# A change to a kernel

A Trainium2 kernel in raw Bass. Each change is traced through the code before it is run; then its result is given, and at the end why.

## The inputs

From the reference program:

~~~python
kernel_name = 'mk_seq_preln_d1_jaxref_r4_938cf9'
~~~

The reference program's inputs, by name, type and shape:

~~~text
L0_attn_hidden_states: float32 [8, 512, 512]
L0_attn_wq_a: float32 [384, 512]
L0_attn_q_norm_w: float32 [384]
L0_attn_wq_b: float32 [3072, 384]
L0_attn_wkv_a: float32 [192, 512]
L0_attn_kv_norm_w: float32 [128]
L0_attn_wkv_b: float32 [4096, 128]
L0_attn_wo: float32 [512, 2048]
L0_ffn_gate_w: float32 [512, 1536]
L0_ffn_up_w: float32 [512, 1536]
L0_ffn_down_w: float32 [1536, 512]
L0_ffn_gate_scale: float32 [1536]
L0_ffn_up_scale: float32 [1536]
L0_ffn_down_scale: float32 [512]
~~~

## The kernel

This version passes the check below. Parts that the changes do not touch are left out, as marked.

~~~python
from contextlib import ExitStack
import concourse.bass as bass
import numpy as np
from concourse import mybir
F32 = mybir.dt.float32
F16 = mybir.dt.float16
F8 = mybir.dt.float8e4
I32 = mybir.dt.int32
U16 = mybir.dt.uint16
ALU = mybir.AluOpType
ACT = mybir.ActivationFunctionType
AX_X = mybir.AxisListType.X
P = 128
B, S, H = 8, 512, 512
NH = 16
QL, KL = 384, 128
DN, DR, DV = 128, 64, 128
DQK = DN + DR
FF = 1536
NT = S // P
NK = H // P
NQ = QL // P
# ... lines 23 to 26 left out
XS = 2.0**6
WS = 2.0**8
QS = 2.0**6
KS = 2.0**6
# ... lines 31 to 37 left out
PROJ = 1.0 / (XS * WS)
QDOWN = SQ / (QS * WS)
NA = QL + KL + DR
FC = FF // 2
# ... lines 42 to 56 left out
RSQRT_OPS = 12
RMS_N = RSQRT_OPS + 1
def build(nc, x, w_a, w_pe, w_nope, w_k, w_v, w_o, norm_cols, kv_norm_row, w_ffn,
          gate_scale, up_scale, down_scale, ident_d, cos_d, sin_d, out):
    ctx = ExitStack()
    with ctx:
        def sb(name, shape, dt):
            return ctx.enter_context(nc.sbuf_tensor(name, shape, dt))
        def sem(name):
            return ctx.enter_context(nc.semaphore(name))
        WA = sb("WA", [P, 2, NK, QL + KL + DR], F16)
        WAB = sb("WAB", [P, 2, NH, QL], F16)
        WPE = sb("WPE", [P, 2, NQ, NH * DR], F16)
        WVO = sb("WVO", [P, NH, 2, H], F16)
        WFF = sb("WFF", [P, 3 * NK * FF], F16)
# ... lines 72 to 78 stand in the diff
        usc = sb("usc", [P, NF], F32)
        ncol = sb("ncol", [P, NQ + 1], F32)
        bn = sb("bn", [P, NT, 6], F32)
        mv = sb("mv", [P, NT, 2], F32)
        ss = sb("ss", [P, NT, 2], F32)
        rs_v = sb("rs_v", [P, 8], F32)
        rs_y = sb("rs_y", [P, 8], F32)
        rs_t = sb("rs_t", [P, 8], F32)
        rs_x = sb("rs_x", [P, NT], F32)
        rs_s = sb("rs_s", [P, NT, 2], F32)
# ... lines 89 to 128 left out
        KRAW = carve(o_q, F32, NT, KL + DR)
        KN, KPE = KRAW[:, :, 0:KL], KRAW[:, :, KL:KL + DR]
        KR = carve(o_q + 3072, F32, NT, DR)
        KTR = carve(o_q + 4096, F32, 4, NT * HR)
        KPN = carve(o_q + 6144, F16, NT, 2 * DR)
        KPL = carve(o_q + 7168, F16, NT, 2 * DR)
        KPE2 = carve(o_q + 6144, F16, 2 * NT * 2 * DR)
        KT = carve(take(2048), F16, 2, S)
        KV = carve(take(2048), F16, 2, NT, KL)
        o_kab = take(2048)
        KAB = carve(o_kab, F16, 2, S)
        KA, KB = KAB[:, 0], KAB[:, 1]
        QT = carve(take(6144), F16, 2, NT, NQ, P)
        o_qpe = take(16384)
        QPE = carve(o_qpe, F16, NH, NT, 2 * DR)
        QN = carve(o_qpe + 9728, F32, NT, QL)
# ... lines 145 to 149 left out
        QHL = carve(o_pt + 8192, F16, 2, NT, QL)
# ... lines 151 to 155 left out
        XR = carve(o_xr, F32, NT, H)
# ... lines 157 to 163 left out
        g_pe = carve(o_pt, F32, NQ, NH * DR)
# ... lines 165 to 171 left out
        f_ring = [carve(o + 4 * FC * i, F32, FC) for o in (o_xt, o_xn) for i in range(2)]
# ... lines 173 to 178 left out
        bank = [ctx.enter_context(nc.psum_tensor(f"bank{i}", [P, 512], F32)) for i in range(4, 8)]
        SC = ctx.enter_context(nc.psum_tensor("scores", [P, 4, 512], F32))
        BQ, BC, BO, BT = bank
        OBANK = (BO, BT, BC, BO)
        OBANK_END = (BO, BT, BC, BQ)
        VBANK_END = ((BQ[:, :], BC[:, :]), (SC[:, 0], SC[:, 1]))
        RBANK = (BO[:, :], BT[:, :])
        SETUP_KBANK = (BQ, BT, BC, BO)
        KBANK = (SC[:, 0], SC[:, 1], BQ, BT)
        QBANK = (BQ, BQ, SC[:, 2], SC[:, 3])
        def any_bank(n):
# ... lines 190 to 200 stand in the diff
            "gu", "th", "gt", "ft", "fh", "fl", "dn", "yt", "yo", "yv",
        )}
        f_ld = [sem(f"f_ld{i}") for i in range(2)]
        q1_t = [sem(f"q1_t{i}") for i in range(2)]
        p_t = [[sem(f"p_t{i}{h}") for h in range(2)] for i in range(2)]
        ld_x0 = [sem(f"ld_x0{t}") for t in range(NT)]
        ld_nope = [sem(f"ld_nope{q}") for q in range(4)]
        ld_o = [sem(f"ld_o{q}") for q in range(4)]
        class Chain:
            def __init__(self, eng, name, base):
                self.eng, self.sem, self.base, self.n = eng, s[name], base, 0
            def add(self, ins):
                self.n += 1
                ins.then_inc(self.sem, 1)
            def wait(self):
                self.eng.wait_ge(self.sem, self.base + self.n)
            def link(self, ins):
                self.add(ins)
                self.wait()
        def tile(t):
            return slice(t * P, (t + 1) * P)
# ... lines 222 to 239 left out
        N_A, N_PE, N_AB, N_AB_FIRST = NK, NQ, NH // 4 * NQ, NQ
        N_W = N_A + N_PE + N_AB_FIRST
        SETUP_N = N_W + N_VO_SETUP
        def ab_step(m):
            hq, j = m // NQ, m % NQ
            dst = (BQ, BC, BT)[m][:, :] if m < N_AB_FIRST else SC[:, m % 3, :]
# ... lines 246 to 248 left out
        def vo_step(h):
            return (BC if h == 0 else BT)[:, :], lambda p: WVO[:, h, p, :], ncol[:, NQ:NQ + 1]
        @block.sync
        def _(sp):
            for t in range(NT):
                sp.dma_start(XN[:, t], x[0, tile(t)]).then_inc(ld_x0[t], 16)
            sp.dma_start(ident[:], ident_d).then_inc(s["ld_id"], 16)
            sp.dma_start(g_a, w_a).then_inc(s["ld_a"], 16)
            sp.dma_start(ncol[:], norm_cols).then_inc(s["ld_const"], 16)
            sp.dma_start(cosT[:], cos_d.rearrange("(t p) d -> p t d", p=P)).then_inc(s["ld_const"], 16)
# ... lines 259 to 276 stand in the diff
                if isinstance(i, int):
                    src = QPE[:, i].rearrange("p t d -> p (t d)")
                else:
                    src = QPE.rearrange("p h t d -> p (h t d)")[:, bass.ds(i * (NT * 2 * DR), NT * 2 * DR)]
                sp.sem_inc(s["turn"])
                sp.dma_start_transpose(Q1[:, par, :].rearrange("p (t q) -> p t q", t=NT), src).then_inc(q1_t[par], 16)
            def prob_rows_hi(g, par, half):
                two = slice(2 * half, 2 * half + 2)
                sp.wait_ge(s["ph"], NT * g + 2 * half + 2)
                sp.sem_inc(s["turn"])
                sp.dma_start_transpose(PT[:, par, 0, two].rearrange("p t k q -> p (t k) q"),
                                       PH[:, par, two, :].rearrange("p t k -> p (t k)")).then_inc(p_t[par][half], 16)
            def prob_rows_lo(g, par, half):
                two = slice(2 * half, 2 * half + 2)
                sp.wait_ge(s["pl"], 2 * g + half + 1)
                sp.sem_inc(s["turn"])
                sp.dma_start_transpose(PT[:, par, 1, two].rearrange("p t k q -> p (t k) q"),
                                       PL[:, par, two, :].rearrange("p t k -> p (t k)")).then_inc(p_t[par][half], 16)
# ... lines 295 to 303 left out
            def weight_chunk(c):
                sp.wait_ge(s["f_a"], c - 1)
                sp.wait_ge(s["f_b"], c - 1)
                sp.dma_start(f_ring[f_set(c)], w_ffn[:, c * FC:(c + 1) * FC]).then_inc(f_ld[c % 2], 16)
            def next_input(b):
                sp.wait_ge(s["qkv"], (b + 1) * 2 * NT)
                if isinstance(b, int) and b == 0:
                    sp.wait_ge(s["qpel"], N_ROT)
                for half in range(2):
                    two = slice(2 * half, 2 * half + 2)
                    sp.dma_start(XN[:, two], xb[bass.ds(b + 1, 1), :, two].rearrange("a p t d -> (a p) t d")).then_inc(
                        s["ld_x"], 16)
            def turn_input(b, p, stg):
                sp.wait_ge(s["xs"], (b + 1) * 2 * NT)
                for half in range(2):
                    two = slice(2 * half, 2 * half + 2)
# ... lines 320 to 340 stand in the diff
                base = b * NH
                stg = STG_FIRST if first else STG
                for i in range(NH):
                    if i == 6:
                        sp.wait_ge(s["qpel"], (b + 1) * N_ROT)
# ... lines 346 to 348 left out
                    if i == 0 and not first:
                        sp.wait_ge(s["stored"], b * (16 * NT))
                        sp.dma_start(XR, xb[bass.ds(b, 1)].rearrange("a p t d -> (a p) t d")).then_inc(s["ld_res"], 16)
# ... lines 352 to 359 left out
                sp.wait_ge(s["ctp"], (b + 1) * N_CT)
                sp.dma_start(DSC, down_scale.rearrange("(a d) -> a d", a=1).broadcast_to((P, H))).then_inc(s["ld_dsc"], 16)
                if first:
                    sp.wait_ge(s["qkv"], 2 * 2 * NT)
# ... lines 364 to 376 stand in the diff
                    sp.wait_ge(s["qpel"], (b + 1) * N_ROT + NT)
                    rope_rows(0, 0)
                    rope_rows(1, 1)
                for t in range(NT):
                    if last and t >= 2:
                        sp.wait_ge(s["yv"], t - 1)
                    else:
                        sp.wait_ge(s["yo"], b * NT + t + 1)
# ... lines 385 to 393 stand in the diff
            batch(B - 1, True)
        @block.tensor
        def _(pe):
            def absorbed_weights(m):
                hq, j = ab_step(m)[:2]
                if j == 0:
# ... lines 400 to 407 stand in the diff
                for i in range(4):
                    h = 4 * hq + i
                    r = pe.matmul(dst[:, tile(i)], lhsT=g_nope[:, h, tile(j)], rhs=g_k[:, h, :],
# ... lines 411 to 419 stand in the diff
                pe.matmul(vo_step(h)[0], lhsT=g_v[:, h, :], rhs=g_o[:, h, :], start=True, stop=True).then_inc(s["vo_psum"], 1)
            def x_transposes(u, t, src):
                pe.wait_ge(s["xn"], u * NT + t + 1)
                for k in range(NK):
                    m = pe.transpose(SC[:, t, tile(k)], src[:, t, tile(k)], ident[:])
                m.then_inc(s["xtp"], 1)
            def latent(which, t, setup=False):
                xt = (lambda p, k: XT[:, p, k, tile(t)]) if setup else (lambda p, k: XT1[:, p, t, k, :])
                c0, c1 = (0, QL) if which == "q" else (QL, NA)
                dst = latent_banks(setup)[which][t][:, 0:c1 - c0]
                for k in range(NK):
                    m = mul3(pe, dst, lambda p: xt(p, k), lambda p: WA[:, p, k, c0:c1], k == 0, k == NK - 1)
                m.then_inc(s["qkv"], 1)
            def setup_latents():
                for t in range(NT):
                    pe.wait_ge(s["xth"], t + 1)
                    pe.wait_ge(s["xtl"], t + 1)
# ... lines 437 to 459 stand in the diff
                    m = mul3(pe, dst, lambda p: QT[:, p, t, j, :],
# ... lines 461 to 490 stand in the diff
            def absorb(h, g):
                if not (isinstance(g, int) and g == 0):
                    pe.wait_ge(s["qal"], g)
                if isinstance(h, int):
                    w = lambda p, j: WAB[:, p, h, tile(j)]
                else:
                    w = lambda p, j: WAB[:, p, :, :].rearrange("p h n -> p (h n)")[:, bass.ds(h * QL + j * P, P)]
                for j in range(NQ):
                    m = mul3(pe, BQ[:, :], lambda p: w(p, j), lambda p: QT[:, p, :, j, :], j == 0, j == NQ - 1)
                m.then_inc(s["qap"], 1)
            def scores(b, pair, par):
# ... lines 502 to 504 left out
                for t in range(NT):
                    if not (isinstance(pair, int) and pair == 0 and par == 0):
                        pe.wait_ge(s["ph"], g * NT + (t - NT + 1))
                    elif isinstance(b, int) and b == 0:
                        pe.wait_ge(s["rot4"], t + 1)
# ... lines 510 to 513 left out
                for t in range(NT):
                    dst = SC[:, t, :]
                    pe.matmul(dst, lhsT=Q1[:, par, tile(t)], rhs=KA[:, :], start=False, stop=False)
                    mul3(pe, dst, lambda p: QA[:, par, p, tile(t)], lambda p: KT[:, p, :], False, True).then_inc(s["sp"], 1)
            def values(b, pair, par):
# ... lines 519 to 521 left out
                for half in range(2):
                    pe.wait_ge(p_t[par][half], (b * (NH // 2) + pair + 1) * 32)
# ... lines 524 to 529 left out
            def values_by_halves(b, par, dsts, ready=()):
                for half in range(2):
                    pe.wait_ge(p_t[par][half], (b + 1) * (NH // 2) * 32)
                    if half < len(ready):
                        pe.wait_ge(*ready[half])
                    cols, two = slice(2 * half * P, 2 * half * P + 2 * P), slice(2 * half, 2 * half + 2)
# ... lines 536 to 585 left out
            def head_step(b, pair, par, first=False, ahead=True, weights=False):
# ... lines 587 to 591 left out
                if weights and (pair * 2 + par + 2) % 4 == 0:
                    pe.wait_ge(s["ab_lo"], (pair * 2 + par + 2) // 4 * NQ)
                if ahead:
                    absorb(pair * 2 + par + 2, b * NH + pair * 2 + par + 2)
                if not first:
                    project_out(b, *before(pair, par))
# ... lines 598 to 609 stand in the diff
                for n in range(N_ROT_FFN + 1, N_ROT):
                    rotated_ahead(b, n)
                head_step(b, 0, 1)
                if first:
# ... lines 614 to 627 left out
                lat = (b + 1) * (2 * NT)
                pe.wait_ge(s["xt1"], (b + 1) * 64)
# ... lines 630 to 636 left out
                pe.wait_ge(s["lat"], lat + 1)
# ... lines 638 to 648 left out
                pe.wait_ge(s["lat"], lat + 2)
# ... lines 650 to 654 left out
            def ffn(b, last, first):
# ... lines 656 to 659 left out
                for t in range(NT):
                    if not last:
                        pe.wait_ge(s["lat"], (b + 1) * (2 * NT) + (3, 4, 5, 7)[t])
                    x_transposes(u, t, XN2)
                def first_gate_up():
                    for c0, c1 in ((0, 2 * P), (2 * P, S)):
                        pe.wait_ge(s["xth"], u * NT + c1 // P)
                        pe.wait_ge(s["xtl"], u * NT + c1 // P)
# ... lines 668 to 715 left out
                ffn(b, last, first)
            pe.wait_ge(s["ld_id"], 16)
            for t in range(NT):
                x_transposes(0, t, XN)
# ... lines 720 to 727 stand in the diff
                batch(b, False)
            batch(B - 1, True)
        @block.scalar
        def _(act):
            def absorbed_hi(m):
                act.wait_ge(s["ab_psum"], m + 1)
                _, _, src, dst, scale = ab_step(m)
                act.activation(dst(0), by_head(src), ACT.Copy, scale=scale).then_inc(s["w_hi"], 1)
            def absorbed_copy(m):
                act.wait_ge(s["ab_psum"], m + 1)
                if m >= N_AB_FIRST + 4:
                    act.wait_ge(s["ab_lo"], m - N_AB_FIRST - 3)
                _, _, src, _, scale = ab_step(m)
                act.activation(WST[:, m % 4, :], src, ACT.Copy, scale=scale).then_inc(s["ab_cp"], 1)
            def output_hi(h):
                act.wait_ge(s["vo_psum"], h + 1)
                src, dst, scale = vo_step(h)
                act.activation(dst(0), src, ACT.Copy, scale=scale).then_inc(s["w_hi"], 1)
            def round_chunk(c):
                k, q = c % 2, f_set(c)
                if c == 0:
                    act.wait_ge(s["w_lo"], SETUP_N)
                act.wait_ge(f_ld[k], 16 * (c // 2) + 16)
                if c >= 2:
                    act.wait_ge(s["f_bw"], c - 1)
                act.activation(f_b8[q], f_ring[q], ACT.Copy, scale=0.5, saturate=False).then_inc(s["f_b"], 1)
                act.wait_ge(s["f_a"], c + 1)
                act.activation(WFF[:, c * FC:(c + 1) * FC], f_a8[q], ACT.Copy).then_inc(s["f_aw"], 1)
# ... lines 756 to 758 left out
                act.activation(f_b16[k], f_b8[q], ACT.Copy, scale=2.0).then_inc(s["f_bw"], 1)
            def x_hi(u):
                for t in range(NT):
                    act.wait_ge(s["xtp"], u * NT + t + 1)
                    act.activation(XT[:, 0, :, tile(t)], SC[:, t, :].rearrange("p (k n) -> p k n", k=NK), ACT.Copy,
                                   scale=XS).then_inc(s["xth"], 1)
            def latent(a, i, setup=False):
                which, t = latents_order(setup)[i]
                n, raw = (QL, QN[:, t, :]) if which == "q" else (KL, KRAW[:, t, :])
                src = latent_banks(setup)[which][t]
                act.wait_ge(s["qkv"], a * (2 * NT) + (i + 1))
                if not (setup and i == 0):
                    act.wait_ge(s["ssq"], a * (2 * NT) + i)
                col = 0 if which == "q" else 1
# ... lines 773 to 829 stand in the diff
                act.wait_ge(s["qap"], g + 1)
                act.activation(QA[:, par, 0, :], BQ[:, :], ACT.Copy, scale=QDOWN).then_inc(s["qah"], 1)
            def probs(g, par, first):
                for t in range(NT):
# ... lines 834 to 836 left out
                    act.activation(P32[:, t, :], SC[:, t, :], ACT.Exp, scale=EXP_SCALE, bias=shift[:, t:t + 1],
                                   accum_out=esum[:, par, t:t + 1]).then_inc(s["ex"], 1)
                    act.activation(PH[:, par, t, :], SC[:, t, :], ACT.Exp, scale=EXP_SCALE,
# ... lines 840 to 884 left out
            def ffn(b, last, first):
                def tanh(c):
                    par = c % 2
                    act.wait_ge(s["gu"], 2 * (b * NF + c) + 1)
                    act.activation(TH[:, par, :], GBANK(c)[:, :], ACT.Tanh, scale=gsc[:, c:c + 1]).then_inc(s["th"], 1)
# ... lines 890 to 924 left out
            for j in range(N_PE):
                act.activation(WPE[:, 0, j, :], g_pe[:, j, :], ACT.Copy,
                               scale=ncol[:, j:j + 1]).then_inc(s["w_hi"], 1)
# ... lines 928 to 936 left out
        def _(dve):
            def split_lo(dst, src, scale, hi):
                return dve.scalar_tensor_tensor(out=dst, in0=src, scalar=scale, in1=hi, op0=ALU.mult, op1=ALU.subtract)
# ... lines 940 to 989 left out
            def layer_norm(dst, src, u):
                for t in range(NT):
                    dve.tensor_scalar(dst[:, t, :], src[:, t, :], mv[:, t, 0:1], rs_y[:, t:t + 1], ALU.subtract,
                                      ALU.mult).then_inc(s["xn"], 1)
            def x_lo(u):
                for t in range(NT):
                    dve.wait_ge(s["xth"], u * NT + t + 1)
                    split_lo(XT[:, 1, :, tile(t)], SC[:, t, :].rearrange("p (k n) -> p k n", k=NK), XS,
                             XT[:, 0, :, tile(t)]).then_inc(s["xtl"], 1)
# ... lines 999 to 1027 left out
            def latents_norm(a, part):
                first, end = ((0, 4), (4, 8), (8, RSQRT_OPS))[part]
                if first == 0:
                    dve.wait_ge(s["ssq"], (a + 1) * 2 * NT)
                ch = Chain(dve, "rms_chain", (a - 1) * RMS_N + first)
                rsqrt(ch, ss[:, :, :], 2 * NT, EPS_RMS, range(first, end))
                if end == RSQRT_OPS:
                    ch.link(dve.tensor_scalar(rs_s[:, :, :], rs_y[:, :].rearrange("p (t c) -> p t c", c=2), QS * PROJ,
                                              None, ALU.mult))
                    assert first + ch.n == RMS_N
# ... lines 1038 to 1070 stand in the diff
                if n >= 2:
                    dve.wait_ge(s["rot"], a * 2 * N_ROT + 2 * n - 2)
                pair = src.rearrange("p (h d two) -> p h d two", d=HR, two=2)
                for m, tab in enumerate((cosT, sinT)):
                    r = dve.tensor_tensor(
                        TRG[:, n % 2, m].rearrange("p (h d two) -> p h d two", d=HR, two=2), pair,
                        tab[:, t, :].unsqueeze(1).unsqueeze(3).broadcast_to((P, NH // 2, HR, 2)), ALU.mult)
                r.then_inc(s["rot4"], 1)
            def rot_lo(a, n):
                half, t = n // NT, n % NT
                heads = slice(half * 8, half * 8 + 8)
                dve.wait_ge(s["qpeh"], a * N_ROT + n + 1)
# ... lines 1083 to 1093 stand in the diff
                _, _, src, dst, scale = ab_step(m)
# ... lines 1095 to 1118 stand in the diff
                output_lo(1)
                rot_products(0, NT, RBANK[0])
                rot_lo(0, NT)
            def qa_lo(g, par):
                dve.wait_ge(s["qah"], g + 1)
                split_lo(QA[:, par, 1, :], BQ[:, :], QDOWN, QA[:, par, 0, :]).then_inc(s["qal"], 1)
            def maxima(g):
                for t in range(NT):
                    dve.wait_ge(s["sp"], NT * g + t + 1)
                    dve.tensor_reduce(mx[:, t:t + 1], SC[:, t, :], AX_X, ALU.max).then_inc(s["mxr"], 1)
# ... lines 1129 to 1131 left out
            def sums_of_head(g, par):
                dve.wait_ge(s["ex"], NT * g + NT)
                dve.tensor_scalar(dsum[:], esum[:, par, :], KS * VS * CS, None, ALU.mult).then_inc(s["den"], 1)
                dve.wait_ge(s["den"], g + 1)
                dve.reciprocal(rden[:], dsum[:]).then_inc(s["rden"], 1)
            def context(n, cols, src=BC):
                dve.wait_ge(s["ctp"], n + 1)
                dve.tensor_scalar(CT[:, 0, cols], src[:, cols], CS, None, ALU.mult).then_inc(s["cth"], 1)
                dve.wait_ge(s["cth"], n + 1)
                split_lo(CT[:, 1, cols], src[:, cols], CS, CT[:, 0, cols]).then_inc(s["ctl"], 1)
            def add_out(g, t, banks=OBANK):
# ... lines 1143 to 1145 left out
                dve.scalar_tensor_tensor(out=XR[:, t, :], in0=banks[t][:, :], scalar=rden[:, t:t + 1],
                                         in1=XR[:, t, :], op0=ALU.mult, op1=ALU.add).then_inc(s["outr"], 1)
            def head_step(i, b, par, ahead=True, chunks=(), part=None, weights=False):
# ... lines 1149 to 1158 left out
                if i == 1:
                    dve.wait_ge(s["ld_res"], b * NH + 16)
# ... lines 1161 to 1223 left out
            def ffn(b, last, first):
                def tile_step(c):
                    n, par = b * NF + c, c % 2
                    dve.wait_ge(s["th"], n + 1)
                    dve.scalar_tensor_tensor(out=GT[:, par, :], in0=TH[:, par, :], scalar=1.0, in1=GBANK(c)[:, :],
                                             op0=ALU.add, op1=ALU.mult).then_inc(s["gt"], 1)
# ... lines 1230 to 1233 left out
                    dve.scalar_tensor_tensor(out=FT[:, par, :], in0=UBANK(c)[:, :], scalar=usc[:, c:c + 1],
                                             in1=GT[:, par, :], op0=ALU.mult, op1=ALU.mult).then_inc(s["ft"], 1)
# ... lines 1236 to 1258 left out
                for t in range(NT):
                    dve.wait_ge(s["dn"], b * (NF - 1 + NT) + NF - 1 + t + 1)
                    dve.scalar_tensor_tensor(out=YT[:, t], in0=SC[:, t, :], scalar=1.0 / FS, in1=DSC, op0=ALU.mult,
                                             op1=ALU.mult).then_inc(s["yt"], 1)
                if last:
                    for t in range(2, NT):
                        dve.wait_ge(s["yt"], b * NT + t + 1)
                        dve.tensor_tensor(XR[:, t, :], XR[:, t, :], YT[:, t], ALU.add).then_inc(s["yv"], 1)
# ... lines 1267 to 1279 left out
            cc = Chain(dve, "c_cols", 0)
            cc.add(dve.tensor_scalar(ncol[:, 0:NQ], ncol[:, 0:NQ], WS, None, ALU.mult))
            cc.add(dve.tensor_scalar(ncol[:, NQ:NQ + 1], ncol[:, NQ:NQ + 1], VS, None, ALU.mult))
            cc.add(dve.scalar_tensor_tensor(out=usc[:], in0=usc[:], scalar=FS / (2 * XS * XS), in1=gsc[:],
                                            op0=ALU.mult, op1=ALU.mult))
            cc.wait()
# ... lines 1286 to 1293 stand in the diff
                batch(b, False)
            batch(B - 1, True)
        @block.gpsimd
        def _(pool):
            def rotate(a, n):
                pool.wait_ge(s["rot4"], a * N_ROT + n + 1)
                if n >= 2:
                    pool.wait_ge(s["qpel"], a * N_ROT + n - 1)
                rq = rot_buf(a, n).rearrange("p (n two) -> p n two", two=2)
                by_cos, by_sin = (TRG[:, n % 2, m].rearrange("p (n two) -> p n two", two=2) for m in range(2))
                pool.tensor_tensor(rq[:, :, 0], by_cos[:, :, 0], by_sin[:, :, 1], ALU.subtract).then_inc(s["rot"], 1)
                pool.tensor_tensor(rq[:, :, 1], by_sin[:, :, 0], by_cos[:, :, 1], ALU.add).then_inc(s["rot"], 1)
            def keys_rotate(a):
                pool.wait_ge(s["lat"], (a + 1) * 2 * NT)
# ... lines 1308 to 1317 left out
                pool.sem_inc(s["kr"], 1)
            def keys_rotated_lo(a):
                pool.wait_ge(s["kph"], a * 2 + 2)
                twice = lambda v: v.unsqueeze(2).broadcast_to((P, NT, 2, DR))
                pool.tensor_tensor(KPL.rearrange("p t (two d) -> p t two d", two=2), twice(KR), twice(KPN[:, :, 0:DR]),
                                   ALU.subtract).then_inc(s["kpl"], 1)
            def head(g, par):
                for half in range(2):
                    two = slice(2 * half, 2 * half + 2)
                    pool.wait_ge(s["ex"], NT * g + 2 * half + 2)
                    pool.wait_ge(s["ph"], NT * g + 2 * half + 2)
# ... lines 1329 to 1335 left out
            def absorbed_halves(m):
                pool.wait_ge(s["ab_cp"], m - N_AB_FIRST + 1)
                _, _, _, dst, _ = ab_step(m)
                pool.tensor_copy(dst(0), by_head(WST[:, m % 4, :])).then_inc(s["ab_hi"], 1)
                pool.wait_ge(s["ab_hi"], m - N_AB_FIRST + 1)
                pool.tensor_tensor(dst(1), by_head(WST[:, m % 4, :]), dst(0), ALU.subtract).then_inc(s["ab_lo"], 1)
            def next_norm(b, t, stg):
                n = b * 2 * NT + 2 * t
                if t == 0:
                    pool.wait_ge(s["ln1_chain"], (b + 1) * 22)
                    pool.sem_inc(s["turn"])
                pool.tensor_scalar(XN[:, t, :], XN[:, t, :], mv[:, t, 0:1], rs_x[:, t:t + 1], ALU.subtract,
                                   ALU.mult).then_inc(s["x32"], 1)
                pool.wait_ge(s["x32"], b * NT + t + 1)
                pool.sem_inc(s["turn"])
                pool.tensor_copy(stg[:, 0, t, :], XN[:, t, :]).then_inc(s["xs"], 1)
                pool.wait_ge(s["xs"], n + 1)
                pool.tensor_tensor(stg[:, 1, t, :], XN[:, t, :], stg[:, 0, t, :], ALU.subtract).then_inc(s["xs"], 1)
            def attention(b, last, first):
                base = b * NH
                if first:
                    pool.wait_ge(s["ab_lo"], 7)
# ... lines 1358 to 1373 left out
            def ffn(b, last, first):
                if not last:
                    keys_rotate(b + 1)
                for c in range(NF):
# ... lines 1378 to 1385 left out
                    if 0 <= n < N_ROT_FFN and not last:
                        rotate(b + 1, n)
                for t in range(2 if last else NT):
                    pool.wait_ge(s["yt"], b * NT + t + 1)
                    pool.tensor_tensor(XR[:, t, :], XR[:, t, :], YT[:, t], ALU.add).then_inc(s["yo"], 1)
            def batch(b, last, first=False):
                attention(b, last, first)
                ffn(b, last, first)
# ... lines 1394 to 1406 stand in the diff
            batch(0, False, first=True)
            with pool.Fori(1, B - 1) as b:
                batch(b, False)
            batch(B - 1, True)
def _tables():
    inv = 1.0 / 10000.0 ** (np.arange(0, DR, 2, dtype=np.float32) / DR)
    f = np.outer(np.arange(S, dtype=np.float32), inv)
    return {
        "ident": np.eye(P, dtype=np.float32),
# ... lines 1416 to 1452 left out
~~~

## The check

Each version is built for the chip and then run in the instruction-level simulator with its race detector on. The run must end, and the outputs must be finite and agree with the reference within bounds. A version can fail by a data race, a semaphore race, a deadlock, NaN or inf, wrong values, a read of memory that it has not written, or a refusal by the build. The simulator fills memory that was never written with NaN and refuses most reads of bytes that still belong to an earlier tile.

## Change 1, to the kernel above

~~~diff
--- before.py
+++ after.py
@@ -72,7 +72,6 @@
         W3 = WFF[:, :].rearrange("p (c w k f) -> p c w k f", c=NF, w=3, k=NK)
         WG, WU, WD = W3[:, :, 0], W3[:, :, 1], WFF[:, :].rearrange("p (c w d) -> p c w d", c=NF, w=3)[:, :, 2]
         ident = sb("ident", [P, P], F32)
-        ident16 = sb("ident16", [P, P], F16)
         cosT = sb("cosT", [P, NT, HR], F32)
         sinT = sb("sinT", [P, NT, HR], F32)
         gsc = sb("gsc", [P, NF], F32)
@@ -190,11 +189,11 @@
             return SC[:, n, :] if n < 4 else bank[n - 4][:, :]
         s = {n: sem(n) for n in (
             "ld_id", "ld_const", "ld_a", "ld_pe", "ld_k", "ld_v", "ld_x", "ld_res", "ld_dsc",
-            "stored", "turn", "c_id16", "c_cols", "k_scaled", "ab_psum", "vo_psum", "w_hi", "w_lo", "ab_cp", "ab_hi", "ab_lo",
+            "stored", "turn", "c_cols", "k_scaled", "ab_psum", "vo_psum", "w_hi", "w_lo", "ab_cp", "ab_hi", "ab_lo",
             "f_a", "f_aw", "f_b", "f_bw", "f_clip", "f_diff", "f_free",
             "ln_chain", "set_chain", "rms_chain", "k_chain",
-            "ln1_chain", "x32", "xs", "xt1", "xn", "xtp", "xth", "xtl", "qkv", "ssq", "qn", "kn", "qtp", "ktp", "qth", "qtl",
-            "kth", "ktl", "kvh", "kvl", "qsh", "qsl", "qt_t", "kt_t", "kr", "kph", "kpl", "kpp", "ka", "kb",
+            "ln1_chain", "x32", "xs", "xt1", "xn", "xtp", "xth", "xtl", "qkv", "ssq",
+            "kvh", "kvl", "qsh", "qsl", "qt_t", "kt_t", "kr", "kph", "kpl",
             "qpp", "rot4", "rot", "qpeh", "qpel",
             "lat", "qap", "qah", "qal", "mxr", "shift",
             "sp", "ex", "ph", "pl", "den", "rden", "ctp", "cth", "ctl", "outp", "outr",
@@ -259,18 +258,15 @@
             sp.dma_start(sinT[:], sin_d.rearrange("(t p) d -> p t d", p=P)).then_inc(s["ld_const"], 16)
             sp.dma_start(gsc[:], gate_scale).then_inc(s["ld_const"], 16)
             sp.dma_start(usc[:], up_scale).then_inc(s["ld_const"], 16)
-            sp.dma_start(g_pe, w_pe).then_inc(s["ld_pe"], 16)
             sp.dma_start(g_kn, kv_norm_row.broadcast_to((P, KL))).then_inc(s["ld_k"], 16)
             sp.dma_start(g_k, w_k).then_inc(s["ld_k"], 16)
+            sp.dma_start(g_pe, w_pe).then_inc(s["ld_pe"], 16)
             for q in range(4):
                 sp.dma_start(g_nope[:, 4 * q:4 * q + 4], w_nope[:, 4 * q:4 * q + 4]).then_inc(ld_nope[q], 16)
             sp.dma_start(g_v, w_v).then_inc(s["ld_v"], 16)
-            for q in range(4):
+            def output_matrix(q):
                 sp.dma_start(g_o[:, 4 * q:4 * q + 4], w_o[:, 4 * q:4 * q + 4]).then_inc(ld_o[q], 16)
-            sp.dma_start(XR, x[0].rearrange("(t p) d -> p t d", p=P)).then_inc(s["ld_res"], 16)
-            sp.wait_ge(s["qkv"], 2 * NT)
-            for c in range(2):
-                sp.dma_start(f_ring[c], w_ffn[:, c * FC:(c + 1) * FC]).then_inc(f_ld[c], 16)
+            output_matrix(0)
             xb = x.rearrange("b (t p) d -> b p t d", p=P)
             ob = out.rearrange("b (t p) d -> b p t d", p=P)
             def rope_rows(i, par):
@@ -320,21 +316,21 @@
                     sp.sem_inc(s["turn"])
                     sp.dma_start_transpose(XT1[:, p, two].rearrange("p t k q -> p (t k) q"),
                                            stg[:, p, two, :].rearrange("p t h -> p (t h)")).then_inc(s["xt1"], 16)
-            def query_rows(b, half):
+            def query_rows(a, half):
                 two = slice(2 * half, 2 * half + 2)
                 for p, made in enumerate(("qsh", "qsl")):
-                    sp.wait_ge(s[made], b * NT + 2 * half + 2)
+                    sp.wait_ge(s[made], a * NT + 2 * half + 2)
                     sp.sem_inc(s["turn"])
                     sp.dma_start_transpose(QT[:, p, two].rearrange("p t k q -> p (t k) q"),
                                            QHL[:, p, two, :].rearrange("p t n -> p (t n)")).then_inc(s["qt_t"], 16)
-            def key_rows(b):
-                sp.wait_ge(s["kvh"], b + 2)
-                sp.wait_ge(s["kvl"], b + 2)
+            def key_rows(a):
+                sp.wait_ge(s["kvh"], a + 1)
+                sp.wait_ge(s["kvl"], a + 1)
                 sp.sem_inc(s["turn"])
                 sp.dma_start_transpose(KT.rearrange("p a (t q) -> p (a t) q", t=NT),
                                        KV.rearrange("p a t k -> p (a t k)")).then_inc(s["kt_t"], 16)
-                sp.wait_ge(s["kph"], b * 2 + 4)
-                sp.wait_ge(s["kpl"], b + 2)
+                sp.wait_ge(s["kph"], a * 2 + 2)
+                sp.wait_ge(s["kpl"], a + 1)
                 sp.sem_inc(s["turn"])
                 sp.dma_start_transpose(KAB.rearrange("p a (t q) -> p (a t) q", t=NT), KPE2).then_inc(s["kt_t"], 16)
             def batch(b, last, first=False):
@@ -364,13 +360,13 @@
                     for c in range(NC_HEADS, NC_HEADS + 4):
                         weight_chunk(c)
                 if not last:
-                    query_rows(b, 0)
+                    query_rows(b + 1, 0)
                     if first:
                         weight_chunk(NC_HEADS + 4)
-                    query_rows(b, 1)
+                    query_rows(b + 1, 1)
                     if first:
                         weight_chunk(NC_HEADS + 5)
-                    key_rows(b)
+                    key_rows(b + 1)
                     if first:
                         for c in range(NC_HEADS + 6, NC_FF):
                             weight_chunk(c)
@@ -385,9 +381,18 @@
                     sp.dma_start(ob[bass.ds(b, 1), :, t].rearrange("a p d -> (a p) d"), XR[:, t]).then_inc(s["stored"], 16)
                 if last:
                     sp.wait_ge(s["stored"], B * 16 * NT)
+            query_rows(0, 0)
+            query_rows(0, 1)
+            output_matrix(1)
+            key_rows(0)
+            sp.dma_start(XR, x[0].rearrange("(t p) d -> p t d", p=P)).then_inc(s["ld_res"], 16)
+            for c in range(2):
+                sp.dma_start(f_ring[c], w_ffn[:, c * FC:(c + 1) * FC]).then_inc(f_ld[c], 16)
             sp.wait_ge(s["qpel"], NT)
             rope_rows(0, 0)
             rope_rows(1, 1)
+            output_matrix(2)
+            output_matrix(3)
             batch(0, False, first=True)
             with sp.Fori(1, B - 1) as b:
                 batch(b, False)
@@ -400,8 +405,10 @@
                     pe.wait_ge(ld_nope[hq], 16)
                 if m < N_AB_FIRST:
                     pe.wait_ge(s["lat"], NT + (1, 3, 3)[m])
-                elif m < N_AB_FIRST + 3:
-                    pe.wait_ge(s["rot4"], m - N_AB_FIRST + 1)
+                elif m < 2 * N_AB_FIRST:
+                    pe.wait_ge(s["lat"], m % 3 + 1)
+                elif m < 3 * N_AB_FIRST:
+                    pe.wait_ge(s["rot4"], m % 3 + 1)
                 else:
                     pe.wait_ge(s["ab_cp"], m - N_AB_FIRST - 2)
                 dst = ab_step(m)[2]
@@ -411,9 +418,9 @@
                                   start=True, stop=True)
                 r.then_inc(s["ab_psum"], 1)
             def output_weights(h):
-                if h == 1:
-                    pe.wait_ge(s["kb"], 1)
-                elif h > 1:
+                if h == 0:
+                    pe.wait_ge(s["ld_v"], 16)
+                if h > 1:
                     pe.wait_ge(s["outr"], (h - 2) * NT + 2)
                 if h % 4 == 0:
                     pe.wait_ge(ld_o[h // 4], 16)
@@ -437,23 +444,6 @@
                     latent("q", t, True)
                 for t in range(NT):
                     latent("k", t, True)
-            def q_transposes(t, dst):
-                pe.wait_ge(s["qn"], t + 1)
-                for j in range(NQ):
-                    m = pe.transpose(dst[:, tile(j)], QN[:, t, tile(j)], ident[:])
-                m.then_inc(s["qtp"], 1)
-            def key_transposes():
-                pe.wait_ge(s["kn"], 1)
-                pe.wait_ge(s["qtl"], NT)
-                for t in range(NT):
-                    m = pe.transpose(BO[:, tile(t)], KN[:, t, :], ident[:])
-                m.then_inc(s["ktp"], 1)
-                pe.wait_ge(s["kph"], 2)
-                pe.wait_ge(s["kpl"], 1)
-                for t in range(NT):
-                    pe.transpose(BT[:, 64 * t:64 * t + 64].bitcast(F16), KPN[:, t, :], ident16[:])
-                    m = pe.transpose(BT[:, 256 + 64 * t:320 + 64 * t].bitcast(F16), KPL[:, t, :], ident16[:])
-                m.then_inc(s["kpp"], 1)
             def rotated(a, n, dst):
                 half, t = n // NT, n % NT
                 for j in range(NQ):
@@ -461,30 +451,28 @@
                              lambda p: WPE[:, p, j, half * 512:(half + 1) * 512], j == 0, j == NQ - 1)
                 m.then_inc(s["qpp"], 1)
             def setup_queries_and_keys():
-                absorbed_weights(0)
-                for t in range(NT):
-                    q_transposes(t, SC[:, t, :])
-                absorbed_weights(1)
-                absorbed_weights(2)
+                for m in range(2 * N_AB_FIRST):
+                    absorbed_weights(m)
                 pe.wait_ge(s["w_lo"], N_A + N_PE)
                 for n in range(NT):
-                    pe.wait_ge(s["qtl"], n + 1)
+                    if n % 2 == 0:
+                        pe.wait_ge(s["qt_t"], 32 * (n // 2 + 1))
+                    if n < N_AB_FIRST:
+                        pe.wait_ge(s["ab_cp"], n + 1)
                     rotated(0, n, SC[:, n, :])
                 pe.wait_ge(s["w_lo"], N_W)
-                key_transposes()
                 absorb(0, 0)
-                for m in range(N_AB_FIRST, N_AB_FIRST + 3):
-                    absorbed_weights(m)
+                absorbed_weights(6)
                 output_weights(0)
+                absorbed_weights(7)
                 absorb(1, 1)
                 output_weights(1)
-                for m in range(N_AB_FIRST + 3, N_AB):
+                for m in range(8, N_AB):
                     absorbed_weights(m)
-                pe.wait_ge(s["ktl"], 1)
                 rotated(0, NT, RBANK[0])
             def rotated_ahead(a, n):
                 if n == 0:
-                    pe.wait_ge(s["qt_t"], a * (2 * NT * 8))
+                    pe.wait_ge(s["qt_t"], a * (2 * NT * 8) + 2 * NT * 8)
                 elif n > 1:
                     pe.wait_ge(s["rot4"], a * N_ROT + n - 1)
                 rotated(a, n, RBANK[n % 2])
@@ -598,12 +586,9 @@
             def attention(b, last, first):
                 base = b * NH
                 if first:
-                    pe.wait_ge(s["ka"], 1)
-                    pe.wait_ge(s["kb"], 1)
                     pe.wait_ge(s["w_lo"], SETUP_N)
                     pe.wait_ge(s["ab_cp"], N_AB - N_AB_FIRST)
-                else:
-                    pe.wait_ge(s["kt_t"], b * 32)
+                pe.wait_ge(s["kt_t"], b * 32 + 32)
                 rotated_ahead(b, N_ROT_FFN)
                 scores(b, 0, 0)
                 absorb(2, base + 2)
@@ -720,8 +705,6 @@
             pe.wait_ge(s["w_lo"], N_A)
             setup_latents()
             pe.wait_ge(s["k_scaled"], 1)
-            pe.wait_ge(s["c_id16"], 1)
-            pe.wait_ge(s["ld_v"], 16)
             setup_queries_and_keys()
             batch(0, False, first=True)
             with pe.Fori(1, B - 1) as b:
@@ -773,57 +756,49 @@
                 act.activation(JUNK[:, 0:n], src[:, 0:n], ACT.Square, scale=float(PROJ / np.sqrt(n)),
                                accum_out=ss[:, t, col:col + 1]).then_inc(s["ssq"], 1)
                 act.activation(raw, src[:, 0:QL if which == "q" else KL + DR], ACT.Copy).then_inc(s["lat"], 1)
-            def kv_hi_setup():
-                act.wait_ge(s["kn"], 1)
-                act.activation(KV[:, 0], KN, ACT.Copy, scale=KS).then_inc(s["kvh"], 1)
             def kv_hi(a):
+                if isinstance(a, int) and a == 0:
+                    act.wait_ge(s["set_chain"], 2 * RMS_N)
                 for t in range(NT):
                     m = act.activation(KV[:, 0, t, :], KN[:, t, :], ACT.Copy, scale=rs_s[:, t, 1:2])
                 m.then_inc(s["kvh"], 1)
             def queries_hi(a, t):
-                if t == 0:
+                if isinstance(a, int) and a == 0:
+                    act.wait_ge(s["set_chain"], RMS_N)
+                elif t == 0:
                     act.wait_ge(s["rms_chain"], a * RMS_N)
                 act.activation(QHL[:, 0, t, :], QN[:, t, :], ACT.Copy, scale=rs_s[:, t, 0:1]).then_inc(s["qsh"], 1)
             def kpe_hi(a):
                 act.wait_ge(s["kr"], a + 1)
                 for half in range(2):
                     act.activation(KPN[:, :, half * DR:(half + 1) * DR], KR, ACT.Copy).then_inc(s["kph"], 1)
-            def q_hi(t, src):
-                act.wait_ge(s["qtp"], t + 1)
-                act.activation(QT[:, 0, t], src[:, 0:QL].rearrange("p (k n) -> p k n", k=NQ), ACT.Copy,
-                               scale=QS).then_inc(s["qth"], 1)
-            def keys_turned():
-                act.wait_ge(s["ktp"], 1)
-                act.activation(KT[:, 0, :], BO[:, :], ACT.Copy, scale=KS).then_inc(s["kth"], 1)
-                act.wait_ge(s["kpp"], 1)
-                act.activation(KA, BT[:, 0:256].bitcast(F16), ACT.Copy).then_inc(s["ka"], 1)
             def rot_hi(a, n):
                 half, t = n // NT, n % NT
                 act.wait_ge(s["rot"], a * 2 * N_ROT + 2 * n + 2)
                 act.activation(QPE[:, half * 8:half * 8 + 8, t, DR * (t % 2):DR * (t % 2) + DR],
                                rot_buf(a, n).rearrange("p (h d) -> p h d", h=NH // 2), ACT.Copy).then_inc(s["qpeh"], 1)
             def setup_queries_and_keys():
-                absorbed_hi(0)
-                for t in range(NT):
-                    q_hi(t, SC[:, t, :])
-                absorbed_hi(1)
-                absorbed_hi(2)
+                for t in range(NT):
+                    queries_hi(0, t)
+                for m in range(N_AB_FIRST):
+                    absorbed_hi(m)
+                for m in range(N_AB_FIRST, 2 * N_AB_FIRST):
+                    absorbed_copy(m)
                 kpe_hi(0)
-                kv_hi_setup()
+                kv_hi(0)
                 rot_hi(0, 0)
                 rot_hi(0, 1)
-                keys_turned()
                 act.wait_ge(s["kvl"], 1)
+                act.wait_ge(s["kpl"], 1)
                 qa_hi(0, 0)
-                absorbed_copy(3)
-                absorbed_copy(4)
+                absorbed_copy(6)
                 rot_hi(0, 2)
-                absorbed_copy(5)
                 output_hi(0)
+                absorbed_copy(7)
                 rot_hi(0, 3)
                 qa_hi(1, 1)
                 output_hi(1)
-                for m in range(6, N_AB):
+                for m in range(8, N_AB):
                     absorbed_copy(m)
                 rot_hi(0, 4)
             def qa_hi(g, par):
@@ -1038,33 +1013,18 @@
                     dve.wait_ge(s["lat"], (a + 1) * 2 * NT)
             def setup_roots(col):
                 dve.wait_ge(s["ssq"], (col + 1) * NT)
-                ch = Chain(dve, "set_chain", col * RSQRT_OPS)
+                ch = Chain(dve, "set_chain", col * RMS_N)
                 rsqrt(ch, ss[:, :, col], NT, EPS_RMS, at=col * NT)
+                ch.link(dve.tensor_scalar(rs_s[:, :, col], rs_y[:, col * NT:col * NT + NT], QS * PROJ, None, ALU.mult))
                 dve.wait_ge(s["lat"], (col + 1) * NT)
-            def keys_norm():
-                for t in range(NT):
-                    m = dve.tensor_scalar(KN[:, t, :], KN[:, t, :], rs_y[:, NT + t:NT + t + 1], PROJ, ALU.mult,
-                                          ALU.mult)
-                m.then_inc(s["kn"], 1)
-            def q_norm():
-                for t in range(NT):
-                    dve.tensor_scalar(QN[:, t, :], QN[:, t, :], rs_y[:, t:t + 1], PROJ, ALU.mult,
-                                      ALU.mult).then_inc(s["qn"], 1)
-            def keys_lo_setup():
-                dve.wait_ge(s["kvh"], 1)
-                split_lo(KV[:, 1], KN, KS, KV[:, 0]).then_inc(s["kvl"], 1)
             def keys_lo(a):
                 dve.wait_ge(s["kvh"], a + 1)
                 for t in range(NT):
                     m = split_lo(KV[:, 1, t, :], KN[:, t, :], rs_s[:, t, 1:2], KV[:, 0, t, :])
                 m.then_inc(s["kvl"], 1)
             def queries_lo(a, t):
-                dve.wait_ge(s["qsh"], (a - 1) * NT + t + 1)
+                dve.wait_ge(s["qsh"], a * NT + t + 1)
                 split_lo(QHL[:, 1, t, :], QN[:, t, :], rs_s[:, t, 0:1], QHL[:, 0, t, :]).then_inc(s["qsl"], 1)
-            def q_lo(t, src):
-                dve.wait_ge(s["qth"], t + 1)
-                split_lo(QT[:, 1, t], src[:, 0:QL].rearrange("p (k n) -> p k n", k=NQ), QS,
-                         QT[:, 0, t]).then_inc(s["qtl"], 1)
             def rot_products(a, n, src):
                 t = n % NT
                 dve.wait_ge(s["qpp"], a * N_ROT + n + 1)
@@ -1083,11 +1043,6 @@
                 hi, lo = (slice(DR * o, DR * o + DR) for o in (t % 2, 1 - t % 2))
                 dve.tensor_tensor(QPE[:, heads, t, lo], rot_buf(a, n).rearrange("p (h d) -> p h d", h=NH // 2),
                                   QPE[:, heads, t, hi], ALU.subtract).then_inc(s["qpel"], 1)
-            def keys_turned():
-                dve.wait_ge(s["kth"], 1)
-                split_lo(KT[:, 1, :], BO[:, :], KS, KT[:, 0, :]).then_inc(s["ktl"], 1)
-                dve.wait_ge(s["ka"], 1)
-                dve.tensor_copy(KB, BT[:, 256:512].bitcast(F16)).then_inc(s["kb"], 1)
             def output_lo(h):
                 weights_lo(N_W + h, *vo_step(h))
             def absorbed_lo(m):
@@ -1095,24 +1050,21 @@
                 weights_lo(N_A + N_PE + m, by_head(src), dst, scale)
             def setup_queries_and_keys():
                 setup_roots(0)
-                q_norm()
-                for t in range(NT):
-                    q_lo(t, SC[:, t, :])
+                for t in range(NT):
+                    queries_lo(0, t)
                 setup_roots(1)
-                absorbed_lo(0)
+                for m in range(N_AB_FIRST):
+                    absorbed_lo(m)
+                dve.wait_ge(s["qt_t"], 64)
                 rot_products(0, 0, SC[:, 0, :])
-                keys_norm()
-                absorbed_lo(1)
-                absorbed_lo(2)
+                keys_lo(0)
                 rot_products(0, 1, SC[:, 1, :])
                 rot_lo(0, 0)
                 rot_products(0, 2, SC[:, 2, :])
-                keys_lo_setup()
                 rot_lo(0, 1)
                 rot_products(0, 3, SC[:, 3, :])
+                qa_lo(0, 0)
                 rot_lo(0, 2)
-                keys_turned()
-                qa_lo(0, 0)
                 output_lo(0)
                 rot_lo(0, 3)
                 qa_lo(1, 1)
@@ -1286,8 +1238,6 @@
             cc.link(dve.tensor_scalar(gsc[:], gsc[:], 0.5 / XS, None, ALU.mult))
             for j in range(N_PE):
                 weights_lo(N_A + j, g_pe[:, j, :], lambda p, j=j: WPE[:, p, j, :], ncol[:, j:j + 1])
-            dve.wait_ge(s["ld_id"], 16)
-            dve.tensor_copy(ident16[:], ident[:]).then_inc(s["c_id16"], 1)
             setup_queries_and_keys()
             batch(0, False, first=True)
             with dve.Fori(1, B - 1) as b:
@@ -1394,13 +1344,17 @@
             pool.wait_ge(s["ld_k"], 32)
             pool.tensor_tensor(g_k, g_k, g_kn.unsqueeze(1).broadcast_to((P, NH, KL)), ALU.mult).then_inc(s["k_scaled"], 1)
             pool.wait_ge(s["ld_const"], 16 * 5)
+            pool.wait_ge(s["qsl"], NT)
             keys_rotate(0)
+            absorbed_halves(3)
             keys_rotated_lo(0)
-            for n in range(NT):
-                rotate(0, n)
-                if n == 2:
-                    absorbed_halves(3)
-            for m in range(4, 9):
+            rotate(0, 0)
+            absorbed_halves(4)
+            rotate(0, 1)
+            absorbed_halves(5)
+            rotate(0, 2)
+            rotate(0, 3)
+            for m in range(6, 9):
                 absorbed_halves(m)
             rotate(0, NT)
             absorbed_halves(9)
~~~

### Trace

1. The diff in order:
   - `ident16` and the semaphores `c_id16`, `qn`, `kn`, `qtp`, `ktp`, `qth`, `qtl`, `kth`, `ktl`, `kpp`, `ka`, `kb` go.
   - SP loads: `g_pe` moves behind `g_k`; `g_o` is split into `output_matrix(q)`; `XR` and the first two `f_ring` loads move later.
   - `query_rows`/`key_rows` take the target batch `a`, with shifted counts on `qsh`, `qsl`, `kvh`, `kvl`, `kph`, `kpl`.
   - SP prologue: `query_rows(0, 0)`, `query_rows(0, 1)`, `key_rows(0)`, touching `QT`, `KT`, `KAB`, `qt_t`, `kt_t`.
   - PE: bank waits for m = 3..8, `output_weights`, setup without transposes, `qt_t` and `kt_t` thresholds.
   - ACT and DVE: `queries_hi/lo`, `kv_hi`, `keys_lo` serve batch 0; `setup_roots` writes `rs_s`.
   - Pool: a wait on `qsl` and a new order of `absorbed_halves`.

2. Steady-state counts. `query_rows` was called with b and waited `b * NT + 2 * half + 2`. The call is now `query_rows(b + 1, …)`, and batch 0 itself contributes 4 to `qsh` and `qsl`. For a=1, half=0 the wait is 6, and `queries_lo` waits `a * NT + t + 1` = 5..8. For keys, a=0 waits `kvh` ≥ 1, `kph` ≥ 2, `kpl` ≥ 1; a=1 waits 2, 4, 2. One `key_rows` adds 32 to `kt_t`, and attention b waits `b * 32 + 32`: 32 at b=0 and 256 at b=7. `rotated_ahead` waits 128 at a=1 and 512 at a=7. The `kt_t` and `qt_t` thresholds are complete totals.

3. Root chain. `setup_roots` has base `col * RMS_N`, 12 links for the root and one for `rs_s`, so it ends at 13 and 26. `queries_hi(0, t)` waits 13 and `kv_hi(0)` waits 26. The scale `rs_s[:, t, 0:1]` or `rs_s[:, t, 1:2]` is therefore written before it is read.

4. Does the early `QHL` write harm `g_pe`? `g_pe` is 3 × 1024 × 4 = 12288 bytes from `o_pt`; `QHL` starts at `o_pt + 8192`, inside row j=2. ACT reads g_pe earlier, DVE's `weights_lo(N_A + j, g_pe…)` waits for those reads on `w_hi` and precedes `setup_queries_and_keys`, whose `set_chain` ACT waits for. The Trainium skill calls the VectorE queue strict FIFO. The overlap closes. What lies at 12288..14336 is in left-out lines.

5. `QN` lies at `o_qpe + 9728`, inside the bytes of heads 9..15 of `QPE`. Setup rotations n=0..3 write heads 0..7, bytes 0..8191. `rot_hi(0, 4)` comes after `rot`, which follows `rot4` on DVE, issued after all of `queries_lo`. No clash.

6. PSUM banks. m = 3, 4, 5 go to SC banks 0, 1, 2 after `lat` ≥ `m % 3 + 1`. `rotated(0, n)` reuses SC[n] after `ab_cp` ≥ n+1 for n = 0..2, so the ACT copy out is complete. m = 6, 7, 8 wait `rot4` ≥ 1, 2, 3, the DVE reads of those banks. m = 9 waits `ab_cp` ≥ 4, the copy of m=6 out of SC0. BT in `output_weights(1)` lost its `kb` wait, but `w_lo` ≥ N_W already covers the m=2 reads. These close.

7. Is there a cycle? SP `query_rows(0, …)` needs only `qsh`, `qsl`. ACT `absorbed_copy(3..5)` needs PE matmuls that wait on `lat` and `ld_nope`. `kpe_hi(0)` needs `kr`, for which Pool waits `qsl` ≥ 4 and `lat` ≥ 8. `absorbed_copy(7)` needs `ab_lo` ≥ 1, made by Pool's first `absorbed_halves(3)`. `key_rows(0)` needs `kvl` and `kpl`, both before any use of `kt_t`. `rope_rows` needs `qpel` ≥ 4, which needs no later SP action. `output_matrix(2)` and `(3)` are first needed at h=8 and h=12, outside setup. No cycle is visible.

8. The late `f_ring` loads used to wait `qkv` ≥ 8. They now follow `kvh` ≥ 1, which comes after `set_chain` 26, `ssq` 8 and `qkv` 8. The ordering survives transitively. `XR` is only delayed.

9. The setup wait on `qt_t`. PE has `if n % 2 == 0: pe.wait_ge(s["qt_t"], 32 * (n // 2 + 1))`: 32 at n=0 and 64 at n=2. SP puts `.then_inc(s["qt_t"], 16)` on four transposes: half 0 hi and lo, half 1 hi and lo. Can the third and fourth be in flight before the first two have landed? Between the halves SP waits only `qsh` ≥ 4 and `qsl` ≥ 4. Those come from `queries_hi(0, t)` and `queries_lo(0, t)` for t = 2, 3, and neither ACT nor DVE waits on `qt_t` there. DVE's `wait_ge(s["qt_t"], 64)` comes later, and `turn` is only incremented on SP. So nothing orders half 1's issue behind half 0's landing.

10. Does the shared ring rescue it? The Trainium skill's DMA page says a transfer's engines, up to 16, finish independently and each posts its own increment, that completion is not FIFO per issuing engine, and that with two transfers in flight on one semaphore a threshold can be filled by the later one's early increments; it advises one semaphore per in-flight slot. Here 32 may be, for example, 16 + 10 + 6, the last 6 from half 1. `rotated(0, 0)` then reads `QT[:, 1, 0]` before the lo rows are complete. The threshold does not identify the two transfers it stands for.

11. Do other partial thresholds behave the same way? `p_t[par][half]`, `q1_t[par]`, `ld_x0[t]`, `ld_nope[q]` and `ld_o[q]` give each separately awaited slot its own semaphore; `xt1` waits 64 and `ld_k` waits 32, the full sets. The old `qt_t` waits were multiples of 64 only. The value 32 at n=0 is the one partial wait that the change adds.

12. Forecast. Counts, banks and order elsewhere hold. The 32-wait on `qt_t` can be met by increments of different DMAs, and the same wait guards the `QT` read, so a data race is its consequence. The ambiguity is in the program order itself, whatever the timing; the semaphore check should report it first.

Verdict before the run: it fails with a semaphore race (chance of passing: 10 in 100).

### Result

The version failed with a semaphore race.

~~~text
SemaphoreRace: PE (I-1444) waits for semaphore $145 qt_t >= 32, which can be met by SP (I-74) (incremented it to 16), SP (I-77) (incremented it to 32) and also by SP (I-80) (incremented it to 48), SP (I-83) (incremented it to 64): on hardware the wait may pass after either.
~~~

## Trying a fix

Steps 9 and 10 found this fault. PE I-1444 is the `32 * (n // 2 + 1)` wait at n=0; SP I-74 and I-77 likely turn half 0, I-80 and I-83 half 1. The repair can count a total that only all four can reach, 64, which the DVE wait already uses.

~~~diff
--- before.py
+++ after.py
@@ -456,6 +456,6 @@
                 pe.wait_ge(s["w_lo"], N_A + N_PE)
                 for n in range(NT):
-                    if n % 2 == 0:
-                        pe.wait_ge(s["qt_t"], 32 * (n // 2 + 1))
+                    if n == 0:
+                        pe.wait_ge(s["qt_t"], 64)
                     if n < N_AB_FIRST:
                         pe.wait_ge(s["ab_cp"], n + 1)
~~~

Four increments of 16 make 64, so no subset can satisfy the wait, and the next `qt_t` increments belong to `query_rows(1, ...)`, long after it. No deadlock is added: SP needs only `qsh` and `qsl` of 4, and neither depends on `rotated(0, n)`. The `kt_t` waits are full totals too. The remaining risk is a fault the first one hid, above all an overlap or bank order in left-out lines. Chance of passing: 83 in 100.

The patched version passed the check.

The run confirms that a wait for all four transposes clears the reported race, and no second failure showed in the simulator; the patched version was not run on a chip. The forecast's "no subset can satisfy the wait" should read no proper subset. The patch cures the fault but adds more order than needed: `rotated(0, 0)` and `rotated(0, 1)` need only half 0 of `QT`, and now wait for half 1's transposes as well.

## Why change 1 failed

The rule is in the message and in the Trainium skill's DMA page: transfers in flight on one semaphore can fill each other's threshold, since completion is not FIFO per issuing engine. A chip could be harmed: `rotated(0, 0)` could read `QT` columns that half 0 has not yet written. Before the change, setup filled `QT` without these transposes, and the printed `qt_t` wait took whole batches, `a * (2 * NT * 8)`.

The trace in hindsight. The forecast was right, and steps 9 and 10 decided it.

Step 8 holds: `kv_hi(0)` waits `set_chain` ≥ 26, `setup_roots(1)` waits `ssq` ≥ 8, and ACT's `latent` waits `qkv` first. Step 9's "`turn` is only incremented on SP" is false if it means that no other engine increments it, since Pool's `next_norm` does so too; what the argument needs is that the printed SP code never waits on `turn`, and that holds.

Step 4 left bytes 12288 to 14336 open and step 7 claimed only that no cycle is visible; the patched version keeps both pieces of code and passed the check. No second fault showed.

To carry over. When a change leaves a wait that counts only some of the increments a DMA semaphore receives, whether it adds the wait or the later DMAs, check whether later DMAs on that semaphore can be issued before the awaited ones have landed; if so, the count does not say which data arrived.
